# A change to a kernel

A Trainium2 kernel in raw Bass. Each change is traced through the code before it is run; then its result is given, and at the end why.

## The inputs

From the reference program:

~~~python
kernel_name = 'mk_early_fusion_d2_tok_img256_r4_790c99'
~~~

The reference program's inputs, by name, type and shape:

~~~text
x: float32 [64, 64, 64, 4]
txt: float32 [64, 32, 64]
L0_tok_W: float32 [128, 4]
L0_tok_b: float32 [128]
L0_attn_Win: float32 [64, 64]
L0_attn_bin_: float32 [64]
L0_attn_Wout: float32 [64, 64]
L0_attn_bout: float32 [64]
L0_attn_A: float32 [4, 64, 64]
L0_attn_Bm: float32 [4, 64, 64]
L0_attn_Cm: float32 [4, 64, 64]
L0_attn_Dm: float32 [4, 64, 64]
L0_ffn_gate_w: float32 [64, 16]
L0_ffn_gate_b: float32 [16]
L0_ffn_w1: float32 [16, 64, 128]
L0_ffn_b1: float32 [16, 128]
L0_ffn_w2: float32 [16, 128, 64]
L0_ffn_b2: float32 [16, 64]
L0_ffn_gamma: float32 [64]
L0_ffn_beta: float32 [64]
L1_attn_Wq: float32 [64, 512]
L1_attn_bq: float32 [512]
L1_attn_Wk: float32 [64, 512]
L1_attn_bk: float32 [512]
L1_attn_Wv: float32 [64, 512]
L1_attn_bv: float32 [512]
L1_attn_Wu: float32 [512, 64]
L1_attn_bu: float32 [64]
L1_ffn_U_i: float32 [64, 64]
L1_ffn_V_i: float32 [64, 64]
L1_ffn_b_i: float32 [64]
L1_ffn_U_f: float32 [64, 64]
L1_ffn_V_f: float32 [64, 64]
L1_ffn_b_f: float32 [64]
L1_ffn_U_c: float32 [64, 64]
L1_ffn_V_c: float32 [64, 64]
L1_ffn_b_c: float32 [64]
L1_ffn_U_o: float32 [64, 64]
L1_ffn_V_o: float32 [64, 64]
L1_ffn_b_o: float32 [64]
~~~

## The kernel

This version passes the check below. Parts that the changes do not touch are left out, as marked.

~~~python
from contextlib import ExitStack
import concourse.bass as bass
from concourse import mybir
F32 = mybir.dt.float32
F32R = mybir.dt.float32r
BF16 = mybir.dt.bfloat16
ALU = mybir.AluOpType
ACT = mybir.ActivationFunctionType
AX_X = mybir.AxisListType.X
def early_fusion(nc, x, txt, tok_W, tok_b, Win, bin_, Wout, bout, A, Bm, Cm, Dm,
                 gate_w, gate_b, w1, b1, w2, b2, gamma, beta,
                 Wq, bq, Wk, bk, Wv, bv, Wu, bu,
                 U_i, V_i, b_i, U_c, V_c, b_c, U_o, V_o, b_o, out):
    NB, TX, D, NF = x.shape
    TT = txt.shape[1]
    T = TX + TT
    NM = T // 2
    NK = NM // 2
    TOK = T * NB
    L = A.shape[0]
    HD = tok_W.shape[0]
    E, _, F = w1.shape
    NH = Wq.shape[1] // D
    NP = NH // 2
    EPS = 1e-5
    NEG = -1e30
    CH = 8
    NC = NM // CH
    KC = 4
    NJ = NK // KC
    QM = 4
    NQ = NM // QM
    RB = 32
# ... lines 34 to 38 left out
    with ExitStack() as ctx:
        def sb(name, shape, dt=F32):
            return ctx.enter_context(nc.sbuf_tensor(name, shape, dt))
# ... lines 42 to 44 left out
        X = sb("X", [128, NM, D])
        UT = sb("UT", [128, NK, 2, D])
        UF = sb("UF", [128, NK, 128])
# ... lines 48 to 51 left out
        XD = sb("XD", [128, TOK])
        EX = sb("EX", [128, 4096])
        LS = sb("LS", [128, 448])
        ident = sb("ident", [128, 128])
        identb = sb("identb", [128, 128], BF16)
# ... lines 57 to 70 left out
        BB = sb("BB", [D, L, 2, D])
        WB = sb("WB", [128, L, WBW + 1])
        scr = sb("scr", [128, 1])
        lnab = sb("lnab", [128, L, 2])
        Cx = sb("Cx", [128, T])
        st = sb("st", [128, 4, NM])
# ... lines 77 to 89 stand in the diff
        mask = sb("mask", [128, RB], BF16)
        maskT = sb("maskT", [128, NP, RB])
        valid = sb("valid", [128, 1])
        W3T = sb("W3T", [128, 3, NP, D])
# ... lines 94 to 102 left out
        sems = {}
        def S(name):
            if name not in sems:
                sems[name] = sem(name)
# ... lines 107 to 116 stand in the diff
        XF = XD[0:D + 1, :]
        CW = 1024
        Xcen, Xsqr, Xnrm = [t[:, 0:512].rearrange("p (m d) -> p m d", d=D) for t in (XC, Y2, Y1)]
        AO = XD
# ... lines 121 to 123 left out
        UTf = UT[:, :, :, :].rearrange("p k h d -> p (k h d)")
# ... lines 125 to 129 left out
        XT = UTf[:, 2048:2560].rearrange("p (n x d) -> p n x d", n=2, x=4)
        HN = NB // 2
# ... lines 132 to 136 left out
        HB = LS[:, 10 * HN:14 * HN].rearrange("p (a c) -> p a c", a=4)
# ... lines 138 to 210 left out
        def bank4(b):
            return PS[:, b, :].rearrange("p (k c) -> p k c", k=KC)
        def grant(eng, name, n):
            for _ in range(n):
                eng.nop().then_inc(S(name), 1)
        def XDp():
            return XD.rearrange("p (m a c) -> p m a c", a=2, c=128)
        def xs_pe(pe, lnp, after):
            for c in range(NC):
                pe.wait_ge(S("ln_o"), lnp * NC + c + 1)
                if c >= 2:
                    pe.wait_ge(S("xs_l"), 2 * (c - 1))
                for k in range(4):
                    last = pe.transpose(PS[:, 4 + c % 2, k * 128:k * 128 + 128],
                                        X[:, c * CH + 2 * k:c * CH + 2 * k + 2, :].rearrange("p m d -> p (m d)"), ident[:, :])
                last.then_inc(S("xs_tp"), 1)
                if c:
                    after(c - 1)
            after(NC - 1)
        def xs_act(act, after):
# ... lines 231 to 250 stand in the diff
                for v in range(1 << r):
                    n = GA >> r
                    UNITS.append((r, r * (NB // GA) + g, GA * g + n * v, n, RB * (r + 1), v == 0, v == (1 << r) - 1))
        JOBS = [0]
# ... lines 255 to 278 left out
        def _(sp):
# ... lines 280 to 282 left out
            for c in XFOLD:
                for s in range(2):
                    sp.dma_start(Xr[64 * s:64 * s + 64, c * CH:(c + 1) * CH, :],
                                 xv[s, :, c * CH:(c + 1) * CH, :]).then_inc(S("ld_x%d" % c), 16)
            tv = txt.rearrange("b (m s) d -> s b m d", s=2)
            for s in range(2):
                sp.dma_start(H[64 * s:64 * s + 64, TX // 2:NM, :], tv[s]).then_inc(S("ld_txt"), 16)
            sp.wait_ge(S("bds0"), 1)
            for s in range(2):
                r = slice(64 * s, 64 * s + 64)
                sp.dma_start(bds[r, 0, r], Win).then_inc(S("ld_bd"), 16)
                sp.dma_start(bds[r, 1:L + 1, r], Dm.rearrange("l o i -> o l i")).then_inc(S("ld_bd"), 16)
                sp.dma_start(bds[r, L + 1, r], Wout).then_inc(S("ld_bd"), 16)
            sp.dma_start(binr[:, :], bin_.rearrange("(a n) -> a n", a=1).to_broadcast([128, D])).then_inc(S("ld_bd"), 16)
            sp.dma_start(boutr[:, :], bout.rearrange("(a n) -> a n", a=1).to_broadcast([128, D])).then_inc(S("ld_bd"), 16)
            for s in range(2):
# ... lines 299 to 308 stand in the diff
            sp.dma_start(bus[0:D, 0:1], bu.rearrange("(p a) -> p a", a=1)).then_inc(S("ld_at"), 16)
            sp.dma_start(Wus[:, :, :], Wu.rearrange("(c p) o -> p c o", p=128)).then_inc(S("ld_at"), 16)
            for g, (u, v, b) in enumerate(((U_i, V_i, b_i), (U_c, V_c, b_c), (U_o, V_o, b_o))):
                sp.dma_start(U3[0:D, g, :], u).then_inc(S("ld_ls"), 16)
                sp.dma_start(U3[D:D + 1, g, :], b.rearrange("(a n) -> a n", a=1)).then_inc(S("ld_ls"), 16)
                for h in range(2):
# ... lines 315 to 320 stand in the diff
                for h in range(2):
                    sp.dma_start(ov[h, :, bass.ds(2 * i, 2), :], X[64 * h:64 * h + 64, bass.ds(2 * i, 2), :]).then_inc(S("st"), 16)
            sp.wait_ge(S("st"), 16 * 2 * (T // 4))
        @block.gpsimd
        def _(pool):
            done = {}
            def seq(ins, name):
                done[name] = done.get(name, 0) + 1
                ins.then_inc(S(name), 1)
                pool.wait_ge(S(name), done[name])
            seq(pool.memset(bds[:, :, :], 0.0), "bds0")
            seq(pool.memset(ident[:, :], 0.0), "id0")
            seq(pool.affine_select(out=ident[:, :], in_=ident[:, :], compare_op=ALU.not_equal, fill=1.0,
                               base=0, pattern=[[-1, 128]], channel_multiplier=1), "ident")
            seq(pool.memset(o128[:, :], 1.0 / HD), "cst")
            seq(pool.memset(cD[:, :], 1.0 / D), "cst")
            seq(pool.memset(mhalf[:, :], -0.5), "cst")
            seq(pool.memset(WB[:, :, :], 0.0), "cst")
            seq(pool.memset(lnab[:, :, 0], 1.0 / D), "cst")
            seq(pool.memset(lnab[:, :, 1], EPS), "cst")
# ... lines 341 to 351 stand in the diff
                r = slice(RB * h, RB * h + RB)
                seq(pool.affine_select(out=mask[r, :], in_=mask[r, :], compare_op=ALU.is_gt, fill=NEG, base=0,
                                   pattern=[[-1, RB]], channel_multiplier=1), "mask")
                seq(pool.affine_select(out=valid[r, :], in_=valid[r, :], compare_op=ALU.is_gt, fill=0.0, base=0,
                                   pattern=[[0, 1]], channel_multiplier=1), "mask")
            seq(pool.memset(maskT[:, :, :], 0.0), "mask")
            for h in range(128 // RB):
                r = slice(RB * h, RB * h + RB)
                seq(pool.affine_select(out=maskT[r, :, :], in_=maskT[r, :, :], compare_op=ALU.is_gt, fill=NEG, base=0,
                                   pattern=[[0, NP], [1, RB]], channel_multiplier=-1), "mask")
            seq(pool.memset(bus[D:128, :], 0.0), "bus0")
            for e in range(E):
                seq(pool.memset(rev[:, e:e + 1], float(E - e)), "rev")
            ln_pool(pool, 0, lambda c: halves(X)[:, c % (NC // 2) * CH:(c % (NC // 2) + 1) * CH, c // (NC // 2), :], order=FOLD)
            pool.wait_ge(S("ld_at"), 16 * 8)
# ... lines 367 to 378 stand in the diff
            with pool.Fori(0, L) as l:
                for j in range(NJ):
# ... lines 381 to 386 stand in the diff
                pool.tensor_tensor(st[:, 3, ln_part(r)], st[:, 2, ln_part(r)], mhalf[:, 0:CH], ALU.pow).then_inc(S("ln_r"), 1)
            def settle(j, r):
                dst = (Ygam, Ynrm)[r]
                power(j, r)
                pool.wait_ge(S("ln_r"), ln_no(j, r))
                pool.tensor_tensor(dst, Ycen[:, r, :, :], st[:, 3, ln_part(r)].unsqueeze(2).to_broadcast([128, CH, D]),
                                   ALU.mult).then_inc(S("ln_o"), 1)
                if r == 0:
                    pool.wait_ge(S("ln_o"), ln_no(j, r))
                    pool.tensor_tensor(dst, dst, gam[:, :].unsqueeze(1).to_broadcast([128, CH, D]), ALU.mult).then_inc(S("f_g"), 1)
# ... lines 397 to 422 left out
        def _(act):
# ... lines 424 to 433 left out
            for i, c in enumerate(XFOLD):
                act.wait_ge(S("ld_x%d" % c), 32)
                act.activation(H[:, c * CH:(c + 1) * CH, :].rearrange("p m d -> p (m d)"), xcol(c, 0), ACT.Identity,
                               bias=wm[:, NF:NF + 1], scale=wm[:, 0:1]).then_inc(S("tok0"), 1)
# ... lines 438 to 445 left out
            with act.Fori(0, L) as l:
                act.activation(scr[:, :], mhalf[:, 0:1], ACT.Gelu)
                for w in range(NJ + 3):
# ... lines 449 to 457 left out
                    if 0 <= w - 3 < NJ:
                        j = w - 3
                        act.wait_ge(S("s_tp"), l * NJ + NJ + j + 1)
                        act.activation(UF[:, j * KC:(j + 1) * KC, :], bank4(4 + j % 2), ACT.Copy).then_inc(S("s_uf"), 1)
            ln_act(act, 1)
            def gates_exp(p):
                m = slice(*GPART[p])
                act.wait_ge(S("gchain"), gates_done(p, GEXP))
                act.activation(gs[:, 4, m], gs[:, 3, m], ACT.Exp).then_inc(S("g_exp"), 1)
            xs_act(act, lambda c: gates_exp(0) if c == 4 else None)
            act.wait_ge(S("p_mm"), 1)
            for h in range(2):
                act.activation(MMs[:, :, h, :], PS[:, 6 + h, 0:2 * D].rearrange("p (c d) -> p c d", d=D), ACT.Copy,
                               scale=D ** -0.5).then_inc(S("MMs"), 1)
# ... lines 472 to 479 stand in the diff
                act.wait_ge(S("ln_c"), ln_no(j, r))
                act.activation(Ysqr[:, r, :, :], Ycen[:, r, :, :], ACT.Square).then_inc(S("ln_q"), 1)
            def turned(j, a):
                if a == 0:
                    act.wait_ge(S("xs_tp"), NC + j + 1)
# ... lines 485 to 516 stand in the diff
                    act.wait_ge(S("a_s"), first_unit(G - 1))
                act.activation(Ub[G % 2][:, :, 2 * half, :], PS[:, 6, :].rearrange("p (b i) -> p b i", i=RB), ACT.Copy).then_inc(S("u_ev0"), 1)
            def z_out(u):
                r, G, b0, n, w = UNITS[u][0:5]
                o = b0 % GA
                for k in range(n // 4):
# ... lines 523 to 528 left out
                    act.activation(Zs[G % 2][:, o + k:o + n:n // 4, :], PS[:, 4, :].rearrange("p (x c) -> p x c", x=4),
                                   ACT.Copy).then_inc(S("z_ev0"), 1)
# ... lines 531 to 595 left out
        def _(dve):
# ... lines 597 to 633 left out
            dve.wait_ge(S("ld_bd"), 16 * 8)
            for j in range(NJ):
                dve.wait_ge(S("w_mm"), j + 1)
# ... lines 637 to 644 stand in the diff
                def back(j):
                    n = l * NJ + j + 1
                    sj = slice(j * KC * 2, (j + 1) * KC * 2)
                    dve.wait_ge(S("s_q"), n)
                    dve.tensor_reduce(st[:, 2, sj], Y2[:, j * 512:j * 512 + 512].rearrange("p (a d) -> p a d", d=D),
                                      AX_X, ALU.add).then_inc(S("s_v0"), 1)
                    dve.wait_ge(S("s_v0"), n)
                    dve.tensor_scalar(st[:, 2, sj], st[:, 2, sj], lnab[:, bass.ds(l, 1), 0], lnab[:, bass.ds(l, 1), 1],
                                      ALU.mult, ALU.add).then_inc(S("s_v"), 1)
# ... lines 654 to 670 left out
            for j in range(NJ):
                dve.wait_ge(S("o_mm"), j + 1)
                hv = view_km(H)[:, j * KC:(j + 1) * KC, :, :]
                dve.tensor_tensor(hv, PS[:, j % 3, :].rearrange("p (k h d) -> p k h d", h=2, d=D), hv, ALU.add).then_inc(S("o_h"), 1)
            ln_dve(dve, 1, H, lambda c: dve.wait_ge(S("o_h"), 2 * (c % (NC // 2)) + 2))
            def gate(p, k):
                a, b = GPART[p]
                n = b - a
                def tile(i):
                    return Y1[:, NM * E * i:NM * E * (i + 1)].rearrange("p (m e) -> p m e", e=E)[:, a:b, :]
                def stat(i):
                    return gs[:, i, a:b]
                def spread(i):
                    return stat(i).unsqueeze(2).to_broadcast([128, n, E])
# ... lines 685 to 691 stand in the diff
                    dve.wait_ge(S("g_exp"), p + 1)
                if p or k:
                    dve.wait_ge(S("gchain"), gates_done(p, k))
                if k == 0:
                    op = dve.tensor_tensor(LG.rearrange("p (q r) e -> p q r e", r=2), lps,
                                           gbr[:, :].unsqueeze(1).unsqueeze(1).to_broadcast([128, n // 2, 2, E]), ALU.add)
                elif k in (1, 7):
                    op = dve.tensor_reduce(stat(k // 7), LG, AX_X, ALU.max)
# ... lines 700 to 707 left out
                elif k == 6:
                    op = dve.scalar_tensor_tensor(LG, K1, -3e38, LG, ALU.mult, ALU.add)
                elif k == 12:
                    op = dve.tensor_tensor(stat(3), stat(1), stat(0), ALU.subtract)
                elif k == 13:
                    op = dve.tensor_scalar(stat(5), stat(4), 1.0, None, ALU.add)
                elif k == 14:
# ... lines 715 to 731 stand in the diff
                dve.wait_ge(S("wsc"), 1)
                for k in range(2):
                    t = slice(0, 2 * NP) if k == 0 else slice(2 * NP, 3 * NP)
                    dve.tensor_reduce(s3[:, t], PS[:, 6 + k, 0:(2 - k) * NP * D].rearrange("p (c d) -> p c d", d=D), AX_X, ALU.add).then_inc(S("s3"), 1)
                dve.wait_ge(S("s3"), 2)
                dve.scalar_tensor_tensor(s3[:, :], s3[:, :], -1.0 / D, b3[:, :, :].rearrange("p a c -> p (a c)"), ALU.mult, ALU.add).then_inc(S("s3"), 1)
                dve.wait_ge(S("s3"), 3)
                for k in range(2):
                    t = slice(0, 2) if k == 0 else slice(2, 3)
                    n = (2 - k) * NP
                    dve.tensor_tensor(W3T[:, t, :, :].rearrange("p a c d -> p (a c) d"), PS[:, 6 + k, 0:n * D].rearrange("p (c d) -> p c d", d=D),
                                      s3[:, 2 * NP * k:2 * NP * k + n].unsqueeze(2).to_broadcast([128, n, D]), ALU.add).then_inc(S("W3T"), 1)
            def first_gates(c):
# ... lines 745 to 756 stand in the diff
            def settle(j, k):
                def step(*ks):
                    return k in ks
                if step(0, 1, 2, 3):
                    q, odd = k // 2, k % 2
                    ps = PS[:, 7, :].rearrange("p (m a d) -> p m a d", a=2, d=D)[:, :, odd, :]
                    y = Ysum[:, q * QM:(q + 1) * QM, :]
                    if odd:
                        dve.wait_ge(S("mo_y"), 4 * j + k)
                        dve.tensor_tensor(y, ps, y, ALU.add).then_inc(S("mo_y"), 1)
                    else:
                        dve.wait_ge(S("mo_tp"), 2 * j + q + 1)
                        dve.tensor_tensor(y, ps, X[:, bass.ds(j * CH + q * QM, QM), :], ALU.add).then_inc(S("mo_y"), 1)
                if step(8):
                    dve.wait_ge(S("f_g"), j + 1)
                    h = H[:, bass.ds(j * CH, CH), :]
                    dve.tensor_tensor(h, h, Ygam, ALU.add).then_inc(S("f_h"), 1)
                    dve.wait_ge(S("f_h"), j + 1)
                r = 0 if k < 8 else 1
                src = H[:, bass.ds(j * CH, CH), :] if r else Ysum
                if step(4, 9):
                    if not r:
                        dve.wait_ge(S("mo_y"), 4 * j + 4)
                    dve.tensor_reduce(st[:, 0, ln_part(r)], src, AX_X, ALU.add).then_inc(S("ln_s"), 1)
                if step(5, 10):
                    dve.wait_ge(S("ln_s"), ln_no(j, r))
                    dve.scalar_tensor_tensor(Ycen[:, r, :, :], st[:, 0, ln_part(r)].unsqueeze(2).to_broadcast([128, CH, D]), -1.0 / D,
                                             src, ALU.mult, ALU.add).then_inc(S("ln_c"), 1)
                if step(6, 11):
                    dve.wait_ge(S("ln_q"), ln_no(j, r))
                    dve.tensor_reduce(st[:, 2, ln_part(r)], Ysqr[:, r, :, :], AX_X, ALU.add).then_inc(S("ln_v0"), 1)
                if step(7, 12):
                    dve.wait_ge(S("ln_v0"), ln_no(j, r))
                    dve.tensor_scalar(st[:, 2, ln_part(r)], st[:, 2, ln_part(r)], 1.0 / D, EPS, ALU.mult, ALU.add).then_inc(S("ln_v"), 1)
                if step(13, 14):
                    a = k - 13
                    r = slice(64 * a, 64 * a + 64)
                    dve.wait_ge(S("xs_h"), 2 * (NC + j) + a + 1)
# ... lines 795 to 818 stand in the diff
                dve.wait_ge(S("a_u"), 4 * G + 2 * half + 2)
                if G >= 2:
                    dve.wait_ge(S("a_s"), first_unit(G - 1))
# ... lines 822 to 947 left out
        def _(pe):
# ... lines 949 to 986 left out
            def normalised(j):
# ... lines 988 to 990 left out
                for k in range(KC):
                    mm = pe.transpose(PS[:, 4 + j % 2, k * 128:k * 128 + 128], xk[:, j * KC + k, :, :].rearrange("p h d -> p (h d)"), ident[:, :])
                mm.then_inc(S("w_tp"), 1)
            def win(j):
# ... lines 995 to 997 left out
                for k in range(KC):
                    mm = pe.matmul(PS[:, j % 3, k * 128:k * 128 + 128], UF[:, j * KC + k, :], bdt[:, 0, :], start=True, stop=True)
                mm.then_inc(S("w_mm"), 1)
            def toeplitz(l, j):
                pe.wait_ge(S("s_uf"), l * NJ + j + 1)
                for tt in range(2 * KC * j, 2 * KC * (j + 1)):
                    o = T // 2 - 1 - tt
                    r = slice(64 * (tt % 2), 64 * (tt % 2) + 64)
                    mm = pe.matmul(PS[r, 6, 0:T], UF[:, tt // 2, r],
# ... lines 1007 to 1009 left out
            def du(l, j):
                if j >= 3:
                    pe.wait_ge(S("s_gelu"), l * NJ + j - 2)
                for k in range(KC):
                    mm = pe.matmul(PS[:, j % 3, k * 128:k * 128 + 128], UF[:, j * KC + k, :],
                                   bdt[:, l + 1, :], start=(k == 0), stop=False)
            def spread(j):
                c = Cx[:, :].rearrange("p (h k s) -> p s k h", h=2, s=2)
                for s in range(2):
                    r = slice(64 * s, 64 * s + 64)
                    mm = pe.matmul(PS[r, j % 3, :].rearrange("p (k h d) -> p k h d", h=2, d=D), ii[:, :].bitcast(F32),
                                   c[:, s, j * KC:(j + 1) * KC, :].unsqueeze(3).to_broadcast([128, KC, 2, D]), start=False, stop=True)
                mm.then_inc(S("s_du"), 1)
            def feature_major(j):
                for k in range(KC):
                    mm = pe.transpose(PS[:, 4 + j % 2, k * 128:k * 128 + 128], UT[:, j * KC + k, :, :].rearrange("p h d -> p (h d)"), ident[:, :])
# ... lines 1026 to 1035 left out
            for j in range(NJ):
# ... lines 1037 to 1041 left out
                feature_major(j)
                if j == 0:
                    pe.wait_ge(S("p_wb"), 2)
                else:
# ... lines 1046 to 1053 stand in the diff
            toeplitz(0, NJ - 1)
            for j in range(1, 3):
                du(0, j)
            def layer(l, last=False):
# ... lines 1058 to 1076 left out
            for j in range(NJ):
# ... lines 1078 to 1082 left out
                for k in range(KC):
                    last = pe.matmul(PS[:, j % 3, k * 128:k * 128 + 128], UF[:, j * KC + k, :], bdt[:, L + 1, :], start=True, stop=True)
                last.then_inc(S("o_mm"), 1)
            pe.wait_ge(S("ld_at"), 16 * 8)
            for k in range(3):
                for c in range(NP):
                    last = pe.transpose(PS[:, 6 + k // 2, (k % 2 * NP + c) * D:(k % 2 * NP + c + 1) * D],
                                        W3s[:, k, c * 128:(c + 1) * 128], ident[0:D, 0:D])
# ... lines 1091 to 1097 stand in the diff
                    r = slice(64 * (m % 2), 64 * (m % 2) + 64)
                    p = int(m >= GPART[1][0])
                    o = (m - GPART[p][0]) // 2 * E
                    last = pe.matmul(PS[:, 2 * p + m % 2, o:o + E], XD[r, m * 128:(m + 1) * 128],
                                     GWs[r, :], start=True, stop=True)
                last.then_inc(S("gt_mm"), 1)
            xs_pe(pe, 1, logits)
            pe.wait_ge(S("W3T"), 2)
            for c in range(NP):
                for h in range(2):
                    r = slice(64 * h, 64 * h + 64)
                    pe.matmul(PS[64 * (c % 2):64 * (c % 2) + 64, 6 + h, c // 2 * D:(c // 2 + 1) * D], W3T[r, 0, c, :], W3T[r, 1, c, :],
                              start=True, stop=True)
            for c in range(NP):
                for h in range(2):
                    r = slice(64 * h, 64 * h + 64)
                    last = pe.matmul(PS[r, 6 + h, (2 + c) * D:(3 + c) * D], W3T[r, 2, c, :], Wus[r, c, :], start=True, stop=True)
# ... lines 1115 to 1142 stand in the diff
                    pe.wait_ge(S("xs_l"), 2 * (NC + j))
                for k in range(QM):
                    last = pe.transpose(PS[:, 7, k * 128:(k + 1) * 128], MO[:, q * 512 + k * 128:q * 512 + (k + 1) * 128], ident[:, :])
                last.then_inc(S("mo_tp"), 1)
            def norm_out(j):
                pe.wait_ge(S("ln_o"), ln_no(j, 1))
                pe.wait_ge(S("mo_y"), 4 * j + 4)
                for k in range(4):
# ... lines 1151 to 1197 stand in the diff
                r, b0 = G // (NB // GA), G % (NB // GA) * GA
                pe.wait_ge(S("u_ev0"), nU)
                pe.wait_ge(S("u_ev1"), nU)
                pe.wait_ge(S("o_ev"), nO)
                pe.wait_ge(S("xt_ev"), nX)
                pe.wait_ge(S("xs_h"), 2 * NC + 4 * r + 4)
                pe.wait_ge(S("xs_l"), 2 * NC + 4 * r + 4)
# ... lines 1205 to 1208 left out
            def score(u):
# ... lines 1210 to 1214 left out
                if r == 0:
                    for x in range(4):
                        for k in range(4):
                            for a in range(2):
                                p = slice(64 * a, 64 * a + 64)
                                mm = pe.matmul(PS[RB * k:RB * k + RB, a, x * 128:(x + 1) * 128], XAb[p, b0 + 4 * x + k, 0:RB],
# ... lines 1221 to 1228 left out
                for a in range(2):
                    mm = pe.matmul(scores(UNITS[u])[:, a, :, RB * r:RB * r + RB], identb[:, :],
                                   mask[:, :].unsqueeze(1).to_broadcast([128, n, RB]), start=False, stop=True)
                mm.then_inc(S("a_s"), 1)
            def turn_s(u):
                pe.wait_ge(S("st_ev"), u + 1)
                for a in range(2):
                    for x in range(4):
                        mm = pe.transpose(PS[:, a, x * 128:(x + 1) * 128], Pb[u % 3][:, a, x * 128:(x + 1) * 128], ident[:, :])
                mm.then_inc(S("a_s"), 1)
            def turn_p(u):
                W = rows(UNITS[u])
# ... lines 1241 to 1243 left out
                for a in range(2):
                    for x in range(4):
                        mm = pe.transpose(PS[0:W, 2 + a, x * 128:(x + 1) * 128], Pb[u % 3][:, a, x * W:(x + 1) * W], ident[:, :])
                mm.then_inc(S("a_t"), 1)
            def turn_keys(u, nU):
# ... lines 1249 to 1252 left out
                for x in range(4):
                    for k in range(m):
                        mm = pe.matmul(PS[w * k:w * k + w, 7, x * D:(x + 1) * D], XAb[0:64, b0 + m * x + k, 0:w], ident[0:64, 0:64],
# ... lines 1256 to 1413 left out
~~~

## The check

Each version is built for the chip and then run in the instruction-level simulator with its race detector on. The run must end, and the outputs must be finite and agree with the reference within bounds. A version can fail by a data race, a semaphore race, a deadlock, NaN or inf, wrong values, a read of memory that it has not written, or a refusal by the build. The simulator fills memory that was never written with NaN and refuses most reads of bytes that still belong to an earlier tile.

## Change 1, to the kernel above

~~~diff
--- before.py
+++ after.py
@@ -77,13 +77,11 @@
         W1f = sb("W1f", [128, E, F])
         GWs = sb("GWs", [128, E])
         gbr = sb("gbr", [128, E])
-        b1s = sb("b1s", [E, F])
-        b1T = sb("b1T", [F, E])
+        gw0 = sb("gw0", [128, E])
+        zo = sb("zo", [128, 2])
         w2s = sb("w2s", [F, E, D])
-        b2f = sb("b2f", [3 * E, 2, D])
-        b2p = sb("b2p", [3 * E, 3, 2 * D], BF16)
         gs = sb("gs", [128, 8, NM])
-        sel = sb("sel", [64 + 3 * E, E, F], BF16)
+        gd = nc.dram_tensor("gd", [NC, E, CH * 128], F32)
         rev = sb("rev", [128, E])
         gam = sb("gam", [128, D])
         bet = sb("bet", [128, D])
@@ -107,10 +105,12 @@
             return sems[name]
         PS = ctx.enter_context(nc.psum_tensor("PS", [128, 8, 512], F32))
         W3s = XD[0:D, 0:3 * NH * D].rearrange("p (a c) -> p a c", a=3)
-        GPX = UT[:, :, :, :].rearrange("p k h d -> p (k h d)").bitcast(BF16)
-        GPT = GPX[:, 0:NM * 3 * E]
-        GP = UF[:, :, :].rearrange("p k c -> p (k c)").bitcast(BF16)
-        PSb = PS[:, :, :].bitcast(BF16)
+        G2 = UT[:, :, :, :].rearrange("p k h d -> p (k h d)")[:, 0:NC * 128].rearrange("p (c e m) -> p c e m", c=NC, e=E)
+        GT = EX[:, 0:NC * 128].rearrange("p (c t) -> p c t", c=NC)
+        b2d = EX[:, 2048:2560].rearrange("p (m d) -> p m d", m=CH)
+        W10 = EX[:, 0:E * F].rearrange("p (e f) -> p e f", e=E)
+        NS = 6
+        GB = UF[:, :, :].rearrange("p k c -> p (k c)").rearrange("p (n c) -> p n c", n=NS)
         MO = BIG[:, 0:2 * 512]
         Rb = Y2[:, 0:2048].rearrange("p (a c) -> p a c", a=4)
         Hb = XC[:, 0:2048].rearrange("p (a c) -> p a c", a=4)
@@ -231,20 +231,26 @@
             for c in range(NC):
                 act.wait_ge(S("xs_tp"), c + 1)
                 for a in range(2):
-                    act.activation(XDp()[0:64, 4 * c:4 * c + 4, a, :], bank4(4 + c % 2)[64 * a:64 * a + 64], ACT.Copy).then_inc(S("xs_h"), 1)
+                    if c + a == 0:
+                        act.wait_ge(S("zo"), 6)
+                    act.activation(XDp()[0:64, 4 * c:4 * c + 4, a, :], bank4(4 + c % 2)[64 * a:64 * a + 64], ACT.Identity,
+                                   bias=zo[0:64, 1:2], scale=zo[0:64, 0:1]).then_inc(S("xs_h"), 1)
                 after(c)
         def xs_dve(dve, after):
             for c in range(NC):
                 for a in range(2):
                     dve.wait_ge(S("xs_h"), 2 * c + a + 1)
-                    dve.tensor_copy(XDp()[64:128, 4 * c:4 * c + 4, a, :], bank4(4 + c % 2)[64 * a:64 * a + 64]).then_inc(S("xs_l"), 1)
+                    if c + a == 0:
+                        dve.wait_ge(S("zo"), 6)
+                    dve.tensor_scalar(XDp()[64:128, 4 * c:4 * c + 4, a, :], bank4(4 + c % 2)[64 * a:64 * a + 64], zo[64:128, 0:1], zo[64:128, 1:2],
+                                      ALU.mult, ALU.add).then_inc(S("xs_l"), 1)
                 after(c)
         GPART = ((0, 2 * CH), (2 * CH, NM))
-        GOPS, GEXP = 24, 13
+        GOPS, GEXP = 19, 13
         def gates_done(p, k):
             return GOPS * p + k
         def gate_bank(c):
-            return 2 + c if c < 2 else 7
+            return 4 + c % 2
         UNITS = []
         for r in range(NR):
             for g in range(NB // GA):
@@ -299,10 +305,12 @@
                 sp.dma_start(W1f[64 * s:64 * s + 64, :, :],
                              w1.rearrange("e h f -> h e f")).then_inc(S("ld_w1"), 16)
                 sp.dma_start(GWs[64 * s:64 * s + 64, :], gate_w).then_inc(S("ld_w1"), 16)
-            sp.dma_start(b1s[:, :], b1).then_inc(S("ld_moe"), 16)
+            sp.dma_start(W10, w1[:, 0, :].rearrange("(a e) f -> a e f", a=1).to_broadcast([128, E, F])).then_inc(S("ld_w1"), 16)
+            sp.dma_start(gw0[:, :], gate_w[0:1, :].to_broadcast([128, E])).then_inc(S("ld_w1"), 16)
             sp.dma_start(w2s[:, :, :], w2.rearrange("e f h -> f e h")).then_inc(S("ld_moe"), 16)
-            for g in range(3):
-                sp.dma_start(b2f[E * g:E * g + E, 0, :], b2).then_inc(S("ld_moe"), 16)
+            sp.wait_ge(S("b2z"), 1)
+            for m in range(CH):
+                sp.dma_start(b2d[m:128:CH, m, :], b2).then_inc(S("ld_moe"), 16)
             for k in range(3):
                 sp.dma_start(b3[:, k, :], (bq, bk, bv)[k].rearrange("(c p) -> p c", p=128), allow_slow_non_contiguous=True).then_inc(S("ld_at"), 16)
                 sp.dma_start(W3s[:, k, :], (Wq, Wk, Wv)[k]).then_inc(S("ld_at"), 16)
@@ -315,6 +323,30 @@
                     sp.dma_start(V3[64 * h:64 * h + 64, g, :], v).then_inc(S("ld_ls"), 16)
             for t, v, n in ((gbr, gate_b, E), (gam, gamma, D), (bet, beta, D)):
                 sp.dma_start(t[:, :], v.rearrange("(a n) -> a n", a=1).to_broadcast([128, n])).then_inc(S("ld_moe"), 16)
+            sp.wait_ge(S("w1c"), 2)
+            for h in range(2):
+                sp.dma_start(W1f[64 * h:64 * h + 1, :, :], b1.rearrange("(a e) f -> a e f", a=1)).then_inc(S("ld_b1"), 16)
+            def gates_write(c):
+                sp.wait_ge(S("g_t"), c + 1)
+                sp.dma_start(gd[c, :, :].rearrange("e t -> (e t)").rearrange("(p t) -> p t", p=128), GT[:, c, :]).then_inc(S("gdw"), 16)
+            def gates_spread(n):
+                if n >= NS:
+                    sp.wait_ge(S("m_x"), n - NS + 1)
+                q, p = n // (E // 2), n % (E // 2)
+                for h in range(2):
+                    sp.dma_start(GB[64 * h:64 * h + 64, n % NS, :],
+                                 gd[q // 2, 2 * p + h:2 * p + h + 1, q % 2 * 512:q % 2 * 512 + 512].to_broadcast([64, 512])).then_inc(S("gb%d" % (n % NS)), 16)
+            for n in range(NQ * E // 2):
+                if n == 0:
+                    gates_write(0)
+                    gates_write(1)
+                    sp.wait_ge(S("gdw"), 32)
+                if n == 22:
+                    for c in range(2, NC):
+                        gates_write(c)
+                if n == 2 * E:
+                    sp.wait_ge(S("gdw"), 16 * NC)
+                gates_spread(n)
             ov = out.rearrange("b (m s) d -> s b m d", s=2)
             with sp.Fori(0, T // 4) as i:
                 sp.wait_ge(S("l_out"), 2 * i + 2)
@@ -341,11 +373,11 @@
             seq(pool.memset(lnab[:, L - 1, 0:1], (1.0 + EPS) / D), "cst")
             seq(pool.memset(lnab[:, L - 1, 1:2], EPS * EPS), "cst")
             seq(pool.tensor_copy(identb[:, :], ident[:, :]), "identb")
-            seq(pool.memset(sel[:, :, :], 0.0), "sel")
-            for g in range(3):
-                for r in range(2):
-                    seq(pool.affine_select(out=sel[:, :, :], in_=sel[:, :, :], compare_op=ALU.not_equal, fill=1.0,
-                                       base=-E * g - 64 * r, pattern=[[-1, E], [0, F]], channel_multiplier=1), "sel")
+            seq(pool.memset(b2d, 0.0), "b2z")
+            for k in range(2):
+                seq(pool.memset(zo[:, k:k + 1], 1.0 - k), "zo")
+                for h in range(2):
+                    seq(pool.memset(zo[64 * h:64 * h + 1, k:k + 1], 1.0 * k), "zo")
             seq(pool.memset(mask[:, :], 0.0), "mask")
             seq(pool.memset(valid[:, :], 1.0), "mask")
             for h in range(NP):
@@ -367,12 +399,9 @@
             pool.wait_ge(S("ld_ls"), 16 * 12)
             for t, f in ((b3[:, :, :], 1.0 / D), (U3[:, 0:3:2, :], 0.5), (V3[:, 0:3:2, :], 0.25), (V3[:, 1, :], 0.5)):
                 seq(pool.tensor_scalar(t, t, f, None, ALU.mult), "wsc")
-            pool.wait_ge(S("ld_moe"), 16 * 8)
-            seq(pool.memset(b2p[:, :, D:2 * D], 0.0), "b2z")
-            for i in range(3):
-                seq(pool.tensor_copy(b2p[:, i, 0:D], b2f[:, i % 2, :]), "b2c")
-                if i < 2:
-                    seq(pool.tensor_tensor(b2f[:, (i + 1) % 2, :], b2f[:, i % 2, :], b2p[:, i, 0:D], ALU.subtract), "b2c")
+            pool.wait_ge(S("ld_w1"), 16 * 6)
+            seq(pool.tensor_tensor(W1f[:, :, :], W1f[:, :, :], W10, ALU.subtract), "w1c")
+            seq(pool.tensor_tensor(GWs[:, :], GWs[:, :], gw0[:, :], ALU.subtract), "w1c")
             pool.wait_ge(S("ln_c"), NC)
             pool.wait_ge(S("ld_bd"), 16 * 8)
             pool.tensor_tensor(H[:, :, :], H[:, :, :], boutr[:, :].unsqueeze(1).to_broadcast([128, NM, D]), ALU.add).then_inc(S("hb"), 1)
@@ -381,6 +410,7 @@
                     ssm_scale(pool, l, j)
             ln_pool(pool, 1, lambda c: X[:, c * CH:(c + 1) * CH, :])
             pool.wait_ge(S("ln_c"), 2 * NC)
+            pool.wait_ge(S("ld_moe"), 16 * 12)
             pool.tensor_tensor(H[:, :, :], H[:, :, :], bet[:, :].unsqueeze(1).to_broadcast([128, NM, D]), ALU.add).then_inc(S("hb"), 1)
             def power(j, r):
                 pool.wait_ge(S("ln_v"), ln_no(j, r))
@@ -472,8 +502,8 @@
                 r = slice(64 * h, 64 * h + 64)
                 act.activation(NPt[r, :, :], PS[r, 6 + h, 2 * D:(2 + NP) * D].rearrange("p (c d) -> p c d", d=D), ACT.Copy).then_inc(S("NPt"), 1)
             def gates_out(c):
-                act.wait_ge(S("gp_tp"), c + 1)
-                act.activation(GP[0:64 + 3 * E, c * CW:(c + 1) * CW], PSb[0:64 + 3 * E, gate_bank(c), :], ACT.Copy).then_inc(S("gp"), 1)
+                act.wait_ge(S("g_tp"), c + 1)
+                act.activation(GT[:, c, :], PS[:, gate_bank(c), 0:128], ACT.Copy).then_inc(S("g_t"), 1)
             for c in range(2):
                 gates_out(c)
             def square(j, r):
@@ -485,32 +515,32 @@
                 r = slice(64 * a, 64 * a + 64)
                 act.activation(XAc[0:64, j, :, a, :, :], PS[r, 7, :].rearrange("p (k s b) -> p k s b", k=4, s=2),
                                ACT.Identity, bias=1.0).then_inc(S("xs_h"), 1)
+            def product_out(q):
+                act.wait_ge(S("m_d"), E // 2 * (q + 1))
+                act.activation(MO[:, q % 2 * 512:q % 2 * 512 + 512], PS[:, 6, :], ACT.Copy).then_inc(S("m_mo"), 1)
             def experts(i, first=False):
-                for qq in range(2):
-                    for e in range(E):
-                        n = i * 2 * E + qq * E + e
-                        P = qq * (E // 2) + e // 2
-                        act.wait_ge(S("m_z"), n + 1)
-                        act.wait_ge(S("m_h"), n + 1)
-                        act.activation(Rb[:, e % 4, :], PS[:, e % 4, :], ACT.Relu, bias=b1T[:, e:e + 1]).then_inc(S("m_r"), 1)
-                        if e == 1 and not (first and qq == 0):
-                            act.wait_ge(S("m_d"), i * 2 * E + qq * E + 4)
-                            act.activation(MO[:, (1 - qq) * 512:(2 - qq) * 512], PS[:, 6, :], ACT.Copy).then_inc(S("m_mo"), 1)
-                        if first and (qq, e) == (0, 12):
-                            gates_exp(1)
-                        if first and P >= 12 and e % 2:
-                            gates_out(P - 10)
-                        if not first and e % 2:
-                            if P in (7, 12):
-                                square(i - 1, (P - 7) // 5)
-                            if P == 14:
-                                turned(i - 1, 0)
-                                turned(i - 1, 1)
+                for P in range(E):
+                    n = i * E + P
+                    act.wait_ge(S("m_z"), n + 1)
+                    if n >= 2:
+                        act.wait_ge(S("m_d"), n - 1)
+                    act.activation(Hb[:, n % 2 * 2:n % 2 * 2 + 2, :], PS[:, n % 2 * 2:n % 2 * 2 + 2, :], ACT.Relu).then_inc(S("m_h"), 1)
+                    if P % (E // 2) == 0 and n:
+                        product_out(n // (E // 2) - 1)
+                    if first and P == 6:
+                        gates_exp(1)
+                    if first and P >= 11 and P < 15:
+                        gates_out(P - 9)
+                    if not first:
+                        if P in (7, 12):
+                            square(i - 1, (P - 7) // 5)
+                        if P == 14:
+                            turned(i - 1, 0)
+                            turned(i - 1, 1)
             experts(0, first=True)
             for i in range(1, NC):
                 experts(i)
-            act.wait_ge(S("m_d"), NQ * E + 4)
-            act.activation(MO[:, 512:1024], PS[:, 6, :], ACT.Copy).then_inc(S("m_mo"), 1)
+            product_out(NQ - 1)
             def u_out(G, half):
                 act.wait_ge(S("a_u"), 4 * G + 2 * half + 1)
                 if G >= 2:
@@ -637,8 +667,6 @@
                 dve.tensor_tensor(ssm_cols(UT, j).rearrange("p (a d) -> p a d", d=D),
                                   PS[:, j % 3, :].rearrange("p (a d) -> p a d", d=D),
                                   binr[:, :].unsqueeze(1).to_broadcast([128, KC * 2, D]), ALU.add).then_inc(S("w_u"), 1)
-            dve.wait_ge(S("p_b1"), 1)
-            dve.tensor_copy(b1T[:, :], PS[:, 7, 0:E]).then_inc(S("b1T"), 1)
             with dve.Fori(0, L) as l:
                 dve.wait_ge(S("s_cps"), l + 1)
                 dve.tensor_copy(Cx[:, :], PS[:, 6, 0:T]).then_inc(S("s_cc"), 1)
@@ -685,7 +713,6 @@
                 LG, SC, K1, K2 = tile(0), tile(1), tile(2), tile(3)
                 revb = rev[:, :].unsqueeze(1).to_broadcast([128, n, E])
                 lps = PS[:, 2 * p:2 * p + 2, 0:n // 2 * E].rearrange("p r (q e) -> p q r e", e=E)
-                gp = GPT.rearrange("p (m g e) -> p m g e", g=3, e=E)[:, a:b, :, :]
                 if k == 0:
                     dve.wait_ge(S("gt_mm"), b // CH)
                 elif k == GEXP:
@@ -715,17 +742,13 @@
                     op = dve.reciprocal(stat(6), stat(5))
                 elif k == 15:
                     op = dve.tensor_tensor(stat(7), stat(4), stat(6), ALU.mult)
-                elif k in (16, 17):
+                elif k < 18:
                     K = K1 if k == 16 else K2
                     op = dve.tensor_tensor(K, K, spread(k - 10), ALU.mult)
-                elif k == 18:
-                    op = dve.tensor_tensor(LG, K1, K2, ALU.add)
-                elif k in (19, 21, 23):
-                    op = dve.tensor_copy(gp[:, :, (k - 19) // 2, :], (LG, SC, K1)[(k - 19) // 2])
-                elif k == 20:
-                    op = dve.tensor_tensor(SC, LG, gp[:, :, 0, :], ALU.subtract)
                 else:
-                    op = dve.tensor_tensor(K1, SC, gp[:, :, 1, :], ALU.subtract)
+                    ca, cb = a // CH, b // CH
+                    op = dve.tensor_tensor(G2[:, ca:cb, :, :].rearrange("p c e m -> p c m e"), K1.rearrange("p (c m) e -> p c m e", m=CH),
+                                           K2.rearrange("p (c m) e -> p c m e", m=CH), ALU.add)
                 op.then_inc(S("gchain"), 1)
             def weights():
                 dve.wait_ge(S("p_w3"), 1)
@@ -745,12 +768,10 @@
                 if c == 0:
                     weights()
                 if c == 1:
-                    dve.wait_ge(S("ld_moe"), 16 * 8)
+                    dve.wait_ge(S("ld_moe"), 16 * 12)
                     dve.wait_ge(S("rev"), E)
-                    for m in (GPART[1][0], NM):
-                        dve.memset(GPX[:, m * 3 * E:(m + 1) * 3 * E], 0.0).then_inc(S("gpz"), 1)
                 if c >= 2:
-                    for k in range((0, 6, 13, 19)[c - 2], (6, 13, 19, GOPS)[c - 2]):
+                    for k in range((0, 6, 13, 17)[c - 2], (6, 13, 17, GOPS)[c - 2]):
                         gate(0, k)
             xs_dve(dve, first_gates)
             gate(1, 0)
@@ -795,24 +816,37 @@
                     dve.tensor_scalar(XAc[64:128, j, :, a, :, :], PS[r, 7, :].rearrange("p (k s b) -> p k s b", k=4, s=2),
                                       1.0, None, ALU.add).then_inc(S("xs_l"), 1)
             SETTLE = {2: (0, 1), 4: (2, 3), 5: (4,), 6: (5,), 7: (6, 7), 9: (8,), 10: (9,), 11: (10,), 12: (11, 12), 15: (13, 14)}
+            def weigh(n):
+                q, p = n // (E // 2), n % (E // 2)
+                dve.wait_ge(S("gb%d" % (n % NS)), 32 * (n // NS + 1))
+                if n >= 4:
+                    dve.wait_ge(S("m_z"), n - 3)
+                dve.tensor_tensor(Rb[:, n % 4, :], XD[:, q * 512:(q + 1) * 512], GB[:, n % NS, :], ALU.mult).then_inc(S("m_x"), 1)
+            def bias_in(c):
+                dve.wait_ge(S("b2x"), c + 1)
+                xc = X[:, c * CH:(c + 1) * CH, :]
+                dve.tensor_tensor(xc, PS[:, gate_bank(c), :].rearrange("p (m d) -> p m d", d=D), xc, ALU.add).then_inc(S("b2a"), 1)
             def experts(i, first=False):
-                for qq in range(2):
-                    for e in range(E):
-                        n = i * 2 * E + qq * E + e
-                        dve.wait_ge(S("m_r"), n + 5)
-                        dve.wait_ge(S("m_g"), n + 1)
-                        dve.wait_ge(S("m_d"), n + 1)
-                        dve.tensor_tensor(Hb[:, e % 4, :], PS[:, 4 + e % 2, :], Rb[:, e % 4, :], ALU.mult).then_inc(S("m_h"), 1)
-                        step = qq * E + e
-                        if first and step < 12:
-                            gate(1, step + 1)
-                        if first and 14 <= step <= GOPS:
-                            gate(1, step - 1)
-                        if not first and e % 2:
-                            for k in SETTLE.get(step // 2, ()):
-                                settle(i - 1, k)
+                for P in range(E):
+                    n = i * E + P
+                    if n + 2 < NQ * E // 2:
+                        weigh(n + 2)
+                    if first:
+                        if P == 0:
+                            bias_in(0)
+                            bias_in(1)
+                        for k in ((1, 2), (3, 4), (5, 6), (7, 8), (9, 10), (11, 12), (), (13, 14, 15), (16, 17), (18,))[P] if P < 10 else ():
+                            gate(1, k)
+                        if P >= 12:
+                            bias_in(P - 10)
+                    else:
+                        for k in SETTLE.get(P, ()):
+                            settle(i - 1, k)
+            weigh(0)
+            weigh(1)
             experts(0, first=True)
             dve.wait_ge(S("hb"), 2)
+            dve.wait_ge(S("b2a"), NC)
             for i in range(1, NC):
                 experts(i)
             def u_out(G, half):
@@ -1046,8 +1080,6 @@
                     toeplitz(0, j - 1)
                 if j + 3 < NJ:
                     win(j + 3)
-            pe.wait_ge(S("ld_moe"), 16 * 8)
-            pe.transpose(PS[:, 7, 0:E], b1s[:, :], ident[0:E, 0:E]).then_inc(S("p_b1"), 1)
             pe.wait_ge(S("w_u"), NJ)
             pe.wait_ge(S("ii"), 2)
             du(0, 0)
@@ -1091,7 +1123,7 @@
             last.then_inc(S("p_w3"), 1)
             def logits(c):
                 if c == 0:
-                    pe.wait_ge(S("ld_w1"), 16 * 4)
+                    pe.wait_ge(S("ld_w1"), 16 * 6)
                     pe.wait_ge(S("o_h"), NJ)
                 pe.wait_ge(S("xs_l"), 2 * c + 2)
                 for m in range(c * CH, (c + 1) * CH):
@@ -1115,28 +1147,23 @@
             last.then_inc(S("p_mm"), 1)
             def gates_turn(c):
                 if c >= 2:
-                    pe.wait_ge(S("gp"), c)
-                for k in range(8):
-                    o = (c * 8 + k) * 3 * E
-                    for r in range(2):
-                        last = pe.transpose(PSb[64 * r:64 * r + 64, gate_bank(c), k * 128:(k + 1) * 128], GPX[:, o:o + 64], identb[:, :])
-                last.then_inc(S("gp_tp"), 1)
-            pe.wait_ge(S("gchain"), gates_done(1, 1))
-            pe.wait_ge(S("gpz"), 2)
-            pe.wait_ge(S("identb"), 1)
+                    pe.wait_ge(S("b2a"), c - 1)
+                pe.transpose(PS[:, gate_bank(c), 0:128], G2[:, c, :, :].rearrange("p e m -> p (e m)"), ident[:, :]).then_inc(S("g_tp"), 1)
+            def bias_out(c):
+                pe.wait_ge(S("g_t"), c + 1)
+                pe.matmul(PS[:, gate_bank(c), :], GT[:, c, :], b2d.rearrange("p m d -> p (m d)"), start=True, stop=True).then_inc(S("b2x"), 1)
+            pe.wait_ge(S("gchain"), gates_done(0, GOPS))
+            pe.wait_ge(S("xs_l"), 2 * NC)
             for c in range(2):
                 gates_turn(c)
+            pe.wait_ge(S("ld_moe"), 16 * 12)
+            for c in range(2):
+                bias_out(c)
             pe.wait_ge(S("NPt"), 2)
-            pe.wait_ge(S("b2c"), 5)
-            pe.wait_ge(S("b2z"), 1)
-            pe.wait_ge(S("sel"), 7)
-            pe.wait_ge(S("ld_moe"), 16 * 8)
-            grant(pe, "m_r", 4)
-            grant(pe, "m_h", 4)
-            grant(pe, "m_d", 4)
-            grant(pe, "m_mo", 2)
+            pe.wait_ge(S("ld_b1"), 32)
+            pe.wait_ge(S("gchain"), gates_done(1, 1))
             def sums_out(j, q):
-                pe.wait_ge(S("m_mo"), 2 * j + q + 3)
+                pe.wait_ge(S("m_mo"), 2 * j + q + 1)
                 if q:
                     pe.wait_ge(S("mo_y"), 4 * j + 2)
                 else:
@@ -1151,47 +1178,40 @@
                     last = pe.transpose(PS[:, 7, k * 128:k * 128 + 128], Ynrm[:, 2 * k:2 * k + 2, :].rearrange("p m d -> p (m d)"), ident[:, :])
                 last.then_inc(S("xs_tp"), 1)
             def down(n):
-                q, p = n // E, n % E
-                if p == 0:
-                    pe.wait_ge(S("m_mo"), q + 2)
-                    for g in range(3):
-                        pe.matmul(PS[:, 6, :], b2p[:, g, :], GP[0:3 * E, q * 512:(q + 1) * 512], start=(g == 0), stop=False)
-                for e in (p, p + 1):
-                    pe.matmul(PS[64 * (e % 2):64 * (e % 2) + 64, 6, :], w2s[:, e, :], Hb[:, e % 4, :],
-                              start=False, stop=(p == E - 2)).then_inc(S("m_d"), 1)
+                q, p = n // (E // 2), n % (E // 2)
+                pe.wait_ge(S("m_h"), n + 1)
+                if p == 0 and q:
+                    pe.wait_ge(S("m_mo"), q)
+                for h in range(2):
+                    mm = pe.matmul(PS[64 * h:64 * h + 64, 6, :], w2s[:, 2 * p + h, :], Hb[:, n % 2 * 2 + h, :], start=(p == 0), stop=(p == E // 2 - 1))
+                mm.then_inc(S("m_d"), 1)
             def up(n):
-                q, p = n // E, n % E
-                pe.wait_ge(S("m_r"), n + 2)
-                for e in (p, p + 1):
-                    r = slice(64 * (e % 2), 64 * (e % 2) + 64)
-                    pe.matmul(PS[:, e % 4, :], W1f[r, e, :], XD[r, q * 512:(q + 1) * 512], start=True, stop=True).then_inc(S("m_z"), 1)
-            def weigh(n):
-                q, p = n // E, n % E
-                pe.wait_ge(S("m_h"), n + 4)
-                for e in (p, p + 1):
-                    r = slice(64 * (e % 2), 64 * (e % 2) + 3 * E)
-                    pe.matmul(PS[:, 4 + e % 2, :], sel[r, e, :], GP[r, q * 512:(q + 1) * 512], start=True, stop=True).then_inc(S("m_g"), 1)
-            for n in range(0, NQ * E, 2):
-                i, P = n // (2 * E), n // 2 % E
-                if n == 0:
-                    pe.wait_ge(S("gp"), 2)
-                if P == 0 and i:
-                    pe.wait_ge(S("gp"), i + 1)
+                p = n % (E // 2)
+                pe.wait_ge(S("m_x"), n + 1)
+                if n >= 2:
+                    pe.wait_ge(S("m_h"), n - 1)
+                for h in range(2):
+                    r = slice(64 * h, 64 * h + 64)
+                    mm = pe.matmul(PS[:, n % 2 * 2 + h, :], W1f[r, 2 * p + h, :], Rb[r, n % 4, :], start=True, stop=True)
+                mm.then_inc(S("m_z"), 1)
+            for n in range(NQ * E // 2):
+                i, P = n // E, n % E
                 up(n)
-                weigh(n)
                 if n:
-                    down(n - 2)
-                if i == 0 and P >= 12:
-                    if P == 12:
+                    down(n - 1)
+                if i == 0 and P >= 10:
+                    if P == 10:
                         pe.wait_ge(S("gchain"), gates_done(1, GOPS))
-                    gates_turn(P - 10)
+                    if P > 11:
+                        bias_out(P - 10)
+                    if P > 10 and P < 15:
+                        gates_turn(P - 9)
                 if i and P in (2, 4):
                     sums_out(i - 1, P // 4)
                 if i and P == 14:
                     norm_out(i - 1)
-            pe.wait_ge(S("m_h"), NQ * E + 4)
-            down(NQ * E - 2)
-            pe.wait_ge(S("m_mo"), NQ + 2)
+            down(NQ * E // 2 - 1)
+            pe.wait_ge(S("m_mo"), NQ)
             pe.wait_ge(S("xs_h"), 4 * NC - 2)
             pe.wait_ge(S("xs_l"), 4 * NC - 2)
             def queries(G, half, nU, nO, nX):
~~~

### Trace

1. Hunks in order.
- Buffers: b1s, b1T, b2f, b2p, sel go; gw0, zo and DRAM gd [NC, E, CH*128] come.
- Views: G2 on UT, GT on EX[:, 0:NC*128], b2d on EX[:, 2048:2560], W10 on EX[:, 0:E*F], GB on UF in NS = 6 slots.
- xs_act, xs_dve: the copy becomes scale and bias by zo; GOPS = 19; gate_bank is 4 + c % 2.
- SP loads: W10, gw0 on ld_w1; eight b2d DMAs on ld_moe after b2z.
- SP: b1 into rows 0 and 64 of W1f (ld_b1), gd writes (gdw), GB broadcasts (gb0..gb5).
- Pool: b2z, zo memsets; two subtractions (w1c); ld_moe wait of 16*12.
- ACT: gates_out, product_out, experts on m_z, m_d, m_h, m_mo.
- DVE: gate step 18 writes G2; weigh (m_x), bias_in (b2a).
- PE: gates_turn, bias_out, up, down; all grants removed.

2. Sizes. `mhalf`-style constants aside, D = 64 (two halves of 64 partitions). XC[:, 0:512] holds CH*D = 512. gd[c] has E*CH*128 elements viewed as 128 partitions against GT[:, c, :] of 128 columns, so E*CH = 128 and E = 16. First_gates has four slices for c = 2..5 and ACT runs gates_out for c = 0, 1 and P - 9 = 2..5, so NC = 6, NM = 48, NK = 24, NQ = 12, and n runs 0..95. UF holds 24*128 = 3072 columns, 512 per slot at NS = 6. W10 covers EX columns 0..2047 at F = 128, b2d 2048..2559, GT 0..767.

3. Counts. ld_w1: 2+2 in the s loop plus W10 and gw0 = 6, matching 16*6. ld_moe: w2s 1, b2d 8, gbr/gam/bet 3 = 12, matching 16*12. zo: two k, each 1 + 2 memsets = 6. w1c 2, ld_b1 two DMAs = 32. All are full totals.

4. Does the SP wait on w1c deadlock? Pool needs ld_at 16*8, ld_ls 16*12, ld_w1 16*6, all issued by SP above `sp.wait_ge(S("w1c"), 2)`. The earlier b2z wait is met by a pool memset ahead of any pool wait on another engine or a DMA. No cycle. The b1 DMA over W1f rows 0 and 64 follows the subtraction by w1c, and PE waits ld_b1 before up(0).

5. GWs: does logits see the subtracted weights? `logits` waits `ld_w1` 16*6, `o_h` NJ and `xs_l`, but not w1c. Pool writes GWs, then later runs ln_pool(pool, 1), and xs_pe waits `ln_o` at lnp*NC + c + 1 before the transposes that lead to logits. The `seq` wait on w1c completes the write before pool goes on, so the chain w1c, ln_o, PE orders it, given that ln_pool raises ln_o as pool's settle does. The same chain puts W10's last read before ACT's first GT write (g_tp follows on PE). EX's other users are left out.

6. Algebra. X is normalised without gain, so its 64 features sum to zero; x0 = -sum of the rest, hence x·W = sum over d>0 of x_d (W_d - W_0). Row 0 and row 64 of XD become 0*x + 1 = 1 by zo (k=0: scale 1, rows 0, 64 get 0; k=1: bias 0, those rows get 1). GWs row 0 becomes 0, W1f row 0 becomes b1. With gate g ≥ 0, relu(g·(xW+b1)) = g·relu(xW+b1). The b2 term: GT partition is e*8+m, b2d[m:128:8, m, :] = b2[e], so the matmul gives [token partition, m, d] = sum over e of gate·b2, added into X chunk c. gd[c, e, m*128+p] matches XD column order m*128+p; q = 2c + half picks 512 columns. Consistent.

7. gdw shared by several DMAs. Waits are 32 after two writes, and 96 after all six; writes 2..5 are issued at n = 22, after the wait for 32 passed. Both are full counts, which the Trainium skill page "DMA: Bandwidth & Descriptors" names as the only safe values.

8. gb slots. Spread n waits m_x ≥ n-5, raised by weigh(n-6), the last reader of the slot. weigh(n) waits 32*(n//6+1): n=6, slot 0, 64. The next pair on that slot (n=12) needs weigh(6) done, so no later increment can fill the count.

9. Deadlock round n = 22. SP waits g_t 3..6, which needs PE at P = 11..14: up(14) needs m_x 15, weigh(14), spread 14, already issued. Spreads 16..21 need m_x ≥ 16 at most, weigh(15), issued at DVE P = 13. DVE order: P=12 weigh(14) (m_z ≥ 11), bias_in(2) (b2x 3, PE at n=12 after up(12), down(11)). PE gates_turn(4) at n=13 waits b2a 3, given at DVE P=12; up(13) needs weigh(13) from P=11. P=15: weigh(17), bias_in(5) waits bias_out(5) at PE n=15. weigh(22) comes at n=20, after all g_t. PE at P=10 waits gchain 38, DVE gives step 18 at P=9 after weigh(11), which needs m_z 8. Gate step 13 at P=7 waits g_exp 2, ACT at P=6 waits gchain 32 from DVE P=5. Every wait is met.

10. Banks 0..3. up(n) writes banks 2*(n%2)+h, one bank per row tile, after m_h ≥ n-1 (ACT read of n-2). Gate part 1 logits lie in banks 2, 3, read at gate(1,0); `gchain` gates_done(1,1) = 20 precedes up. Hb slot reuse: ACT waits m_d ≥ n-1, down(n-2). Rb slot: weigh waits m_z ≥ n-3. The first write to Rb (Y2) follows ln pass 1, whose squares DVE itself consumed earlier and waited for (`ln_v0`); the first write to Hb (XC), by ACT, follows Pool's last read of XC through `ln_o`, PE and `m_z`.

11. Banks 4, 5. gates_turn(0,1) waits xs_l 12; each xs_l follows its xs_h. bias_out(c) waits g_t c+1, bias_in waits b2x, gates_turn(c≥2) waits b2a ≥ c-1, bias_in(c-2) on the same bank. In xs, ACT's a=1 read and DVE's a=0 read use different quadrants.

12. Bank 6. down with p=0 has start=True on each column tile, own quadrants, so neither clears the other. down(8) waits m_mo 1, product_out(0), issued by ACT at n=8 after m_d ≥ 8. First write follows NPt 2. MO half reuse: product_out(2) at n=24 overwrites the half that sums_out(0,0) read at PE n=18; m_d ≥ 24 comes from a later PE matmul, and matmuls complete in order per "TensorE: Matmul & The Clock Gate". sums_out(j,q) waits m_mo 2j+q+1, its own product.

13. X in place. bias_in writes X chunk c after b2x, later on PE than the xs transposes. settle reads X after `b2a` NC. Does pool read X for H? The printed pool lines add bet to H only; ln_pool's body is left out.

14. UF and UT reuse. GB writes follow gdw, g_t, g_tp, hence the o_mm matmuls that read UF. G2 step 18 follows gt_mm, later than feature_major. weigh(0) reads XD written by ACT and DVE: xs_h through DVE's waits, xs_l through PE's wait 12, g_tp, g_t, gdw, gb0. The removed identb wait on PE is covered by the ln_o chain.

15. Weighing. No race, cycle or count error shows in the printed lines. Legality doubts remain: the stepped partition DMA `b2d[m:128:CH, m, :]`, on dim 0, and gd declared without a kind; the Trainium skill does not say either is refused. The riskiest new access is the GB slot overwrite, closed by `sp.wait_ge(S("m_x"), n - NS + 1)`. The forecast is a pass.

Verdict before the run: it passes the check (chance of passing: 66 in 100).

### Result

The version passed the check. It also gave the right result on a Trainium2 chip.

## Why change 1 passed

A near version failed with a data race:

~~~text
RaceCondition: Single-core race (core 0)
READ(bet) without proper synchronization with prior op WRITE(bet) that updates ld_moe to 192, but this READ only waited on ld_moe >= 144. The prior op is SDMA packets on HWDGE queue of SP (qSPDynamicHW) engines 0,1,2,3,4,5,6,7,8,9,10,11,12,13,14,15 (#57 on engine 0).
Prior Instruction I-111 :  SP DMACopy out=[dt.float32@bet_set:[[64, 128], [1, 64]]] in=[dt.float32@in_L0_ffn_beta_set:[[0, 128], [1, 64]]] queue=qSPDynamicHW mode=Copy oob_is_err=True cce_op=AluOpType.bypass single_packet=False ant_dge_precooked=True  update:S[ld_moe]+=16
[cut]
~~~

From that version to this one:

~~~diff
--- before.py
+++ after.py
@@ -411,4 +411,5 @@
             ln_pool(pool, 1, lambda c: X[:, c * CH:(c + 1) * CH, :])
             pool.wait_ge(S("ln_c"), 2 * NC)
+            pool.wait_ge(S("ld_moe"), 16 * 12)
             pool.tensor_tensor(H[:, :, :], H[:, :, :], bet[:, :].unsqueeze(1).to_broadcast([128, NM, D]), ALU.add).then_inc(S("hb"), 1)
             def power(j, r):
~~~

The change rewrote the loads counted on ld_moe: w2s (1), eight b2d DMAs, and gbr, gam, bet (3), so 12 DMAs and a full count of 16 * 12 = 192. It also removed Pool's only printed wait on that semaphore, `pool.wait_ge(S("ld_moe"), 16 * 8)`, which stood above the b2p split and protected Pool's reads of bet and gam in the earlier kernel. The new `pool.wait_ge(S("ld_moe"), 16 * 12)` directly above `pool.tensor_tensor(H, H, bet ...)` restores that order, and it covers the later `gam` read in `settle` too.

The near version lacks this line. Its message names the pair: the SP DMA I-111 writes bet and brings ld_moe to 192, while the read had waited only on ld_moe >= 144, nine DMAs' worth, which stops short of gbr, gam and bet. That 144 came through some other chain the message does not show. The reader is likely Pool's bet add, the one printed read of bet and the one the hunk guards.

The rule comes from the Trainium skill page "DMA: Bandwidth & Descriptors": a DMA's data has landed only at its full increment, and with several DMAs in flight on one semaphore a partial count names no bytes. The simulator pass settles nothing about the chip; the chip run gave the right result separately.

The trace in hindsight. Steps 7 to 12 carried the forecast. Step 3 recounted ld_moe to 12 DMAs, 192, and called the waits full totals, but never tied Pool's new wait to the bet read or listed the removed 16 * 8 wait, the place where the near version failed; step 15 named the GB slots as riskiest instead. Steps 5, 10, 13 and 14 rested on left-out bodies (ln_pool, the ln pass, EX's other users), and step 2 inferred its sizes. The build and the chip run settle step 15's doubts: the stepped-partition DMA into b2d and gd without a kind were accepted.

To carry over. When a change removes a block that holds an engine's wait on a shared DMA semaphore, list every later read on that engine of any buffer loaded under that semaphore, and check that each still stands behind a wait for the recounted full total.
